# Router logits computed from the fp32 transposed activations with column-tiled fp32 matmuls, replacing the hi/lo float32r split

A Trainium2 kernel in raw Bass, reviewed for correctness before it was run.

## The reference

~~~python
import numpy as np
import jax
import jax.numpy as jnp
def _softmax(x, axis=-1):
    return jax.nn.softmax(x, axis=axis)
def _gelu(x):
    return jax.nn.gelu(x, approximate=True)
def _silu(x):
    return jax.nn.silu(x)
def _sigmoid(x):
    return jax.nn.sigmoid(x)
def _layernorm(x, axis=-1, eps=1e-05):
    m = jnp.mean(x, axis=axis, keepdims=True)
    v = jnp.var(x, axis=axis, keepdims=True)
    return (x - m) / jnp.sqrt(v + eps)
def _scatter_add(tgt, idx, src, axis=0):
    return tgt.at[idx].add(src)
def _segment_sum(src, seg, n):
    return jax.ops.segment_sum(src, seg, n)
kernel_name = 'mk_adaln_ffn_d1_seqx_r4_23ee62'
def setup_inputs(seed: int=0):
    np.random.seed(seed)
    _w = jnp.asarray
    def _rec_inputs():
        import jax
        import jax.numpy as jnp
        _rk = jax.random.key(seed)
        x = -0.0003929 + 0.9999 * jax.random.normal(jax.random.fold_in(_rk, 1), (2, 1024, 256), jnp.float32)
        _lenS = 1024 - jax.random.randint(jax.random.fold_in(_rk, 7), (2,), 0, max(1, 1024 // 4) + 1, jnp.int32)
        _lenS2 = 1024 - jax.random.randint(jax.random.fold_in(_rk, 8), (2,), 0, max(1, 1024 // 4) + 1, jnp.int32)
        cond_256 = -0.0209273 + 1.04763 * jax.random.normal(jax.random.fold_in(_rk, 11), (2, 64), jnp.float32)
        return (x, cond_256)
    x, cond_256 = _rec_inputs()
    def _L0_cond_setup():
        import jax, jax.numpy as jnp
        import numpy as np
        EPS = 1e-08
        def hamilton(q1, q2):
            w1, x1, y1, z1 = (q1[..., i, :] for i in range(4))
            w2, x2, y2, z2 = (q2[..., i, :] for i in range(4))
            w = w1 * w2 - x1 * x2 - y1 * y2 - z1 * z2
            x = w1 * x2 + x1 * w2 + y1 * z2 - z1 * y2
            y = w1 * y2 - x1 * z2 + y1 * w2 + z1 * x2
            z = w1 * z2 + x1 * y2 - y1 * x2 + z1 * w2
            return jnp.stack([w, x, y, z], axis=-2)
        def _normalize(q):
            return q / jnp.sqrt(jnp.sum(q * q, axis=0, keepdims=True) + EPS)
        key = jax.random.key(seed)
        k1, k2, k3, k4 = jax.random.split(key, 4)
        B, T, d_model = (4, 1024, 256)
        quat_dim = d_model // 4
        x = jax.random.normal(k1, (B, T, d_model), dtype=jnp.float32)
        q_left = jax.random.normal(k2, (4, quat_dim), dtype=jnp.float32)
        q_right = jax.random.normal(k3, (4, quat_dim), dtype=jnp.float32)
        spectral_gate = jax.random.uniform(k4, (1, 1, 1, quat_dim), dtype=jnp.float32)
        return {'x': x, 'q_left': q_left, 'q_right': q_right, 'spectral_gate': spectral_gate}
    _L0_cond_all = _L0_cond_setup()
    _L0_cond_in = {k: v for k, v in _L0_cond_all.items() if k in ('q_right', 'spectral_gate')}
    del _L0_cond_all
    def _L0_ffn_setup():
        import jax, jax.numpy as jnp
        import numpy as np
        E = 8
        key = jax.random.key(seed)
        k0, k1, k2, k3 = jax.random.split(key, 4)
        B, S, H, F = (4, 1024, 256, 1024)
        x = jax.random.normal(k0, (B, S, H), jnp.float32)
        Wr = jax.random.normal(k1, (E, H), jnp.float32) * 0.02
        W1 = jax.random.normal(k2, (E, H, F), jnp.float32) * 0.02
        b1 = jnp.zeros((E, F), jnp.float32)
        W2 = jax.random.normal(k3, (E, F, H), jnp.float32) * 0.02
        b2 = jnp.zeros((E, H), jnp.float32)
        return {'x': x, 'Wr': Wr, 'W1': W1, 'b1': b1, 'W2': W2, 'b2': b2}
    _L0_ffn_all = _L0_ffn_setup()
    _L0_ffn_in = {k: v for k, v in _L0_ffn_all.items() if k in ('Wr', 'W1', 'b1', 'W2', 'b2')}
    del _L0_ffn_all
    return {'x': x, 'cond_256': cond_256, 'L0_cond_q_right': _L0_cond_in['q_right'], 'L0_cond_spectral_gate': _L0_cond_in['spectral_gate'], 'L0_ffn_Wr': _L0_ffn_in['Wr'], 'L0_ffn_W1': _L0_ffn_in['W1'], 'L0_ffn_b1': _L0_ffn_in['b1'], 'L0_ffn_W2': _L0_ffn_in['W2'], 'L0_ffn_b2': _L0_ffn_in['b2']}
def reference(x, cond_256, L0_cond_q_right, L0_cond_spectral_gate, L0_ffn_Wr, L0_ffn_W1, L0_ffn_b1, L0_ffn_W2, L0_ffn_b2):
    import jax
    import jax.numpy as jnp
    def _L0_cond_ref(x, q_left, q_right, spectral_gate):
        import jax, jax.numpy as jnp
        import numpy as np
        EPS = 1e-08
        def hamilton(q1, q2):
            w1, x1, y1, z1 = (q1[..., i, :] for i in range(4))
            w2, x2, y2, z2 = (q2[..., i, :] for i in range(4))
            w = w1 * w2 - x1 * x2 - y1 * y2 - z1 * z2
            x = w1 * x2 + x1 * w2 + y1 * z2 - z1 * y2
            y = w1 * y2 - x1 * z2 + y1 * w2 + z1 * x2
            z = w1 * z2 + x1 * y2 - y1 * x2 + z1 * w2
            return jnp.stack([w, x, y, z], axis=-2)
        def _normalize(q):
            return q / jnp.sqrt(jnp.sum(q * q, axis=0, keepdims=True) + EPS)
        B, T, d_model = x.shape
        quat_dim = d_model // 4
        x_quat = x.reshape(B, T, 4, quat_dim)
        x_spectral = jnp.fft.fft(x_quat, axis=1)
        x_filtered = jnp.fft.ifft(x_spectral * spectral_gate, axis=1).real.astype(x.dtype)
        q_left_n = _normalize(q_left)
        q_right_n = _normalize(q_right)
        conj_sign = jnp.array([1.0, -1.0, -1.0, -1.0], dtype=x.dtype)[:, None]
        q_right_conj = q_right_n * conj_sign
        x_right = hamilton(x_filtered, q_right_conj)
        x_rotated = hamilton(q_left_n, x_right)
        return x_rotated.reshape(B, T, d_model)
    def _L0_ffn_ref(x, Wr, W1, b1, W2, b2):
        import jax, jax.numpy as jnp
        import numpy as np
        E = 8
        B, S, H = x.shape
        xf = x.reshape(-1, H)
        probs = jax.nn.softmax(xf @ Wr.T, axis=-1)
        eid = E - 1
        h = jax.nn.gelu(xf @ W1[eid] + b1[eid], approximate=False)
        y = (h @ W2[eid] + b2[eid]) * probs[:, eid:eid + 1]
        return y.reshape(B, S, H)
    x = x + _L0_ffn_ref(_L0_cond_ref(x, cond_256, L0_cond_q_right, L0_cond_spectral_gate), L0_ffn_Wr, L0_ffn_W1, L0_ffn_b1, L0_ffn_W2, L0_ffn_b2)
    return x
_drawn_inputs = setup_inputs
def setup_inputs(seed=0):
    import zlib
    import numpy as np
    out = dict(_drawn_inputs(seed))
    spreads = {'L0_ffn_b1': (0.0, 0.8), 'L0_ffn_b2': (0.0, 0.613)}
    factors = {'cond_256': 4.916,
     'L0_cond_q_right': 4.464,
     'L0_cond_spectral_gate': 7.619,
     'L0_ffn_Wr': 8.0,
     'L0_ffn_W1': 4.579,
     'L0_ffn_W2': 4.243}
    for name, (base, spread) in spreads.items():
        noise = np.random.default_rng([zlib.crc32(name.encode()), seed]).standard_normal(out[name].shape)
        drawn = base * np.exp(spread * noise) if base else spread * noise
        out[name] = jnp.asarray(drawn.astype(out[name].dtype))
    for name, factor in factors.items():
        out[name] = (out[name] * factor).astype(out[name].dtype)
    return out
~~~

## The kernel before

This version passed the check below.

~~~python
from contextlib import ExitStack
import numpy as np
import concourse.bass as bass
from concourse import mybir
F32 = mybir.dt.float32
F32R = mybir.dt.float32r
ALU = mybir.AluOpType
ACT = mybir.ActivationFunctionType
AX = mybir.AxisListType
P = 128
EPS = 1e-8
def rotation_terms():
    w, x, y, z = range(4)
    B = [[(w, 1), (x, 1), (y, 1), (z, 1)],
         [(x, -1), (w, 1), (z, -1), (y, 1)],
         [(y, -1), (z, 1), (w, 1), (x, -1)],
         [(z, -1), (y, -1), (x, 1), (w, 1)]]
    J = [[0, -1, -1, -1], [1, 0, -1, 1], [1, 1, 0, -1], [1, -1, 1, 0]]
    component = np.zeros((4, 4, 4), int)
    sign = np.zeros((4, 4, 4), np.float32)
    for o in range(4):
        for c in range(4):
            terms = [B[o][c]] + [(B[k][c][0], J[o][k] * B[k][c][1]) for k in range(4) if k != o]
            for t, (q, s) in enumerate(terms):
                component[o, c, t], sign[o, c, t] = q, s
    return component, sign
def adaln_ffn(nc, x, small, W1_first, W1_rest, W2, b2, out):
    n_batch, n_seq, C = x.shape
    F = W1_first.shape[2] + W1_rest.shape[2]
    LANES = C // 4
    BLOCK = 512
    N_BLOCKS = n_batch * n_seq // BLOCK
    LAST = N_BLOCKS - 1
    TT = BLOCK // P
    SQ = 32
    QUADS = P // SQ
    KC = C // P
    FT = F // P
    SLOTS = 4
    LAG = 2
    N_QUAT = 4 + 16 + 1
    NE = (small.shape[1] - KC * N_QUAT - 16 - FT) // KC
    WARM_UP = 7
    CHUNK = 2 * P
    N_CHUNKS = F // CHUNK
    W2_TILES = 2
    assert C == KC * P == CHUNK and KC == 2 and FT == 2 * N_CHUNKS and N_CHUNKS == 4
    x_blocks = x.rearrange("a (b p j) c -> (a b) p j c", p=P, j=TT)
    x_squares = x.rearrange("a (b t n) (q c) -> (a b) q t n c", t=SQ, n=QUADS * TT, q=QUADS)
    out_blocks = out.rearrange("a (b p j) c -> (a b) p j c", p=P, j=TT)
    with ExitStack() as ctx:
        def sb(name, shape, dt=F32):
            return ctx.enter_context(nc.sbuf_tensor(name, shape, dt))
        def sem(name):
            return ctx.enter_context(nc.semaphore(name))
        ident = sb("ident", [P, P])
        lane_eye = sb("lane_eye", [P, SQ])
        AT_SIGNS = KC * N_QUAT
        AT_ROUTER = AT_SIGNS + 16
        AT_B1 = AT_ROUTER + KC * NE
        quats = sb("quats", [P, AT_B1 + FT])
        lane_quats = quats[:, 0:AT_SIGNS].rearrange("p (k n) -> p k n", k=KC)
        left_terms = lane_quats[:, :, 0:4]
        right_terms = lane_quats[:, :, 4:20]
        gate = lane_quats[:, :, 20:21]
        signs = quats[:, AT_SIGNS:AT_ROUTER]
        wr_cols = quats[:, AT_ROUTER:AT_B1].rearrange("p (k e) -> p k e", k=KC)
        b1_cols = quats[:, AT_B1:]
        squares = sb("squares", [P, KC, 2 + 1 + 4 + 1])
        norms = sb("norms", [P, 2, KC])
        inv_norms = sb("inv_norms", [P, 2, KC])
        minus_half = sb("minus_half", [P, 2, KC])
        signed = sb("signed", [P, KC, 16])
        terms = sb("terms", [P, KC * 4, 4])
        M = sb("M", [P, KC, 4])
        gated = sb("gated", [P, KC, 4])
        R_raw = sb("R_raw", [P, KC * 4, SQ])
        inv_both = sb("inv_both", [P, KC])
        R = sb("R", [P, KC * 4, SQ])
        w1_raw = sb("w1_raw", [P, KC, F])
        b2_all = sb("b2_all", [P, C])
        w2 = sb("w2", [P, FT, C])
        w1_hi = sb("w1_hi", [P, KC, F], F32R)
        w1_lo = sb("w1_lo", [P, KC, F], F32R)
        wr_hi_lo = sb("wr_hi_lo", [P, KC, QUADS, SQ], F32R)
        w2_parts = sb("w2_parts", [P, FT, 2, C], F32R)
        x_in = sb("x_in", [P, TT, C])
        x_sq = sb("x_sq", [P, QUADS * TT, LANES])
        xT = sb("xT", [P, KC, BLOCK])
        xT_hi = [sb(f"xT_hi{i}", [P, KC, BLOCK], F32R) for i in range(2)]
        xT_lo = [sb(f"xT_lo{i}", [P, KC, BLOCK], F32R) for i in range(2)]
        h_all = sb("h_all", [P, SLOTS, BLOCK])
        h_hi = sb("h_hi", [P, SLOTS, BLOCK], F32R)
        h_lo = sb("h_lo", [P, SLOTS, BLOCK], F32R)
        logits_hi_lo = sb("logits_hi_lo", [P, TT, SQ])
        logits = sb("logits", [P, TT, NE])
        logit_max = sb("logit_max", [P, TT])
        shifted = sb("shifted", [P, TT, NE])
        e_const = sb("e_const", [P, 1])
        exps = sb("exps", [P, TT, NE])
        exp_sum = sb("exp_sum", [P, TT])
        inv_sum = sb("inv_sum", [P, TT])
        prob = sb("prob", [P, TT])
        rest = sb("rest", [P, TT, C])
        part = sb("part", [P, TT, C])
        y = sb("y", [P, TT, C])
        warm = sb("warm", [P, P])
        gelu_scratch = sb("gelu_scratch", [P, 1])
        acc = [ctx.enter_context(nc.psum_tensor(f"acc{j}", [P, 512], F32)) for j in range(TT)]
        acc_high = [bank[:, 0:C] for bank in acc]
        acc_low = [bank[:, C:2 * C] for bank in acc]
        pre = [ctx.enter_context(nc.psum_tensor(f"pre{i}", [P, 512], F32)) for i in range(2)]
        lT_bank = ctx.enter_context(nc.psum_tensor("lT_bank", [P, 512], F32))
        extra = ctx.enter_context(nc.psum_tensor("extra", [P, 512], F32))
        logitsT = lT_bank[:, :].rearrange("p (j s t) -> p j s t", j=TT, s=QUADS)
        HALF = BLOCK // 2
        xT_ps = [bank[:, :].rearrange("p (k t) -> p k t", k=KC) for bank in acc[2:]]
        wr_ps = extra[:, 0:KC * NE].rearrange("p (k e) -> p k e", k=KC)
        first_fold_banks = [bank[:, 0:CHUNK] for bank in acc[:KC]]
        fold_banks = [None] + [bank[:, :].rearrange("p (k f) -> p k f", k=KC) for bank in (lT_bank, extra, acc[3])]
        q_loaded = sem("q_loaded")
        first_x_loaded = [sem(f"first_x_loaded{i}") for i in range(2)]
        w1_loaded = [sem(f"w1_loaded{i}") for i in range(2)]
        w2_loaded = [sem(f"w2_loaded{i}") for i in range(FT // W2_TILES)]
        b2_loaded = sem("b2_loaded")
        x_loaded = sem("x_loaded")
        x_sq_loaded = sem("x_sq_loaded")
        stored = sem("stored")
        warm_zeroed = sem("warm_zeroed")
        zeroed = sem("zeroed")
        ident_ready = sem("ident_ready")
        consts_ready = sem("consts_ready")
        wr_padded = sem("wr_padded")
        step = sem("step")
        norms_ready = sem("norms_ready")
        inv_norms_ready = sem("inv_norms_ready")
        R_raw_ready = sem("R_raw_ready")
        R_ready = sem("R_ready")
        folded = sem("folded")
        wr_folded = sem("wr_folded")
        wr_hi_ready = sem("wr_hi_ready")
        wr_lo_ready = sem("wr_lo_ready")
        w1_first_hi_ready = sem("w1_first_hi_ready")
        w1_first_lo_ready = sem("w1_first_lo_ready")
        w1_hi_ready = sem("w1_hi_ready")
        w1_lo_ready = sem("w1_lo_ready")
        w2_hi_ready = sem("w2_hi_ready")
        w2_lo_ready = sem("w2_lo_ready")
        first_x_turned = sem("first_x_turned")
        x_turned = sem("x_turned")
        xT_hi_ready = sem("xT_hi_ready")
        xT_lo_ready = sem("xT_lo_ready")
        logitsT_done = sem("logitsT_done")
        logits_turned = sem("logits_turned")
        logits_summed = sem("logits_summed")
        max_ready = sem("max_ready")
        shifted_ready = sem("shifted_ready")
        exps_ready = sem("exps_ready")
        sum_ready = sem("sum_ready")
        inv_sum_ready = sem("inv_sum_ready")
        prob_ready = sem("prob_ready")
        rest_ready = sem("rest_ready")
        pre_done = sem("pre_done")
        h_hi_ready = sem("h_hi_ready")
        h_ready = sem("h_ready")
        h_lo_ready = sem("h_lo_ready")
        acc_done = sem("acc_done")
        tile_done = sem("tile_done")
        part_ready = sem("part_ready")
        y_ready = sem("y_ready")
        block = ctx.enter_context(nc.Block())
        def chunk(i):
            return slice(i * CHUNK, (i + 1) * CHUNK)
        def store(engine, j):
            engine.wait_ge(y_ready, TT * LAST + j + 1)
            engine.dma_start(out_blocks[LAST, :, j, :], y[:, j, :]).then_inc(stored, 16)
        @block.sync
        def _(sp):
            sp.dma_start(w1_raw[:, :, chunk(0)], W1_first).then_inc(w1_loaded[0], 16)
            for i in range(2):
                tiles = slice(i * TT // 2, (i + 1) * TT // 2)
                sp.dma_start(x_in[:, tiles, :], x_blocks[0, :, tiles, :]).then_inc(first_x_loaded[i], 16)
            sp.dma_start(w1_raw[:, :, CHUNK:], W1_rest).then_inc(w1_loaded[1], 16)
            for i in range(FT // W2_TILES):
                tiles = slice(i * W2_TILES, (i + 1) * W2_TILES)
                sp.dma_start(w2[:, tiles, :], W2[i]).then_inc(w2_loaded[i], 16)
            def load_squares(b):
                for q in range(QUADS):
                    sp.dma_start(x_sq[q * SQ:(q + 1) * SQ, :, :], x_squares[b, q]).then_inc(x_sq_loaded, 16)
            load_squares(1)
            sp.dma_start(b2_all[:, :], b2.to_broadcast([P, C])).then_inc(b2_loaded, 16)
            for b in range(N_BLOCKS):
                if b > 0:
                    sp.wait_ge(y_ready, TT * b)
                    sp.dma_start(out_blocks[b - 1], y[:, :, :]).then_inc(stored, 16)
                if b + 2 < N_BLOCKS:
                    sp.wait_ge(x_turned, KC * (b + 1))
                    load_squares(b + 2)
                if b < LAST:
                    sp.wait_ge(rest_ready, TT * (b + 1))
                    sp.dma_start(x_in[:, :, :], x_blocks[b + 1]).then_inc(x_loaded, 16)
            for j in range(0, TT, 2):
                store(sp, j)
            sp.wait_ge(stored, 16 * (LAST + TT))
        @block.gpsimd
        def _(pool):
            nc.gpsimd.memset(ident[:, :], 0.0).then_inc(zeroed, 1)
            pool.wait_ge(zeroed, 1)
            nc.gpsimd.affine_select(out=ident[:, :], in_=ident[:, :], compare_op=ALU.not_equal, fill=1.0,
                                    base=0, pattern=[[-1, P]], channel_multiplier=1).then_inc(ident_ready, 1)
            nc.gpsimd.memset(minus_half[:, :, :], -0.5).then_inc(consts_ready, 1)
            nc.gpsimd.memset(e_const[:, :], float(np.e)).then_inc(consts_ready, 1)
            nc.gpsimd.memset(wr_hi_lo[:, :, :, :].bitcast(F32), 0.0).then_inc(wr_padded, 1)
            pool.wait_ge(consts_ready, 2)
            pool.wait_ge(norms_ready, 2)
            nc.gpsimd.tensor_tensor(inv_norms[:, :, :], norms[:, :, :], minus_half[:, :, :],
                                    ALU.pow).then_inc(inv_norms_ready, 1)
            for b in range(N_BLOCKS):
                pool.wait_ge(max_ready, b + 1)
                nc.gpsimd.tensor_tensor(shifted[:, :, :], logits[:, :, :],
                                        logit_max[:, :].unsqueeze(2).to_broadcast([P, TT, NE]),
                                        ALU.subtract).then_inc(shifted_ready, 1)
                pool.wait_ge(shifted_ready, b + 1)
                nc.gpsimd.tensor_tensor(exps[:, :, :], e_const[:, :].unsqueeze(2).to_broadcast([P, TT, NE]),
                                        shifted[:, :, :], ALU.pow).then_inc(exps_ready, 1)
        @block.scalar
        def _(act):
            act.dma_start(quats[:, :], small).then_inc(q_loaded, 16)
            act.wait_ge(warm_zeroed, 1)
            nc.scalar.activation(gelu_scratch[:, :], warm[:, 0:1], ACT.Gelu)
            def split_x(b, k):
                act.wait_ge(x_turned, KC * (b - 1) + k + 1)
                nc.scalar.activation(xT_hi[b % 2][:, k, :], xT[:, k, :], ACT.Copy).then_inc(xT_hi_ready, 1)
            def split_first_x(half):
                act.wait_ge(first_x_turned, half + 1)
                nc.scalar.activation(xT_hi[0][:, :, half * HALF:(half + 1) * HALF], xT_ps[half],
                                     ACT.Copy).then_inc(xT_hi_ready, 1)
            def split_w1(i):
                act.wait_ge(folded, KC * (i + 1))
                nc.scalar.activation(w1_hi[:, :, chunk(i)], fold_banks[i], ACT.Copy).then_inc(w1_hi_ready, 1)
            def split_router():
                act.wait_ge(wr_folded, 1)
                act.wait_ge(wr_padded, 1)
                nc.scalar.activation(wr_hi_lo[:, :, :, 0:NE],
                                     wr_ps.unsqueeze(2).to_broadcast([P, KC, QUADS, NE]),
                                     ACT.Copy).then_inc(wr_hi_ready, 1)
            def gelu(b, f):
                act.wait_ge(pre_done, FT * b + f + 1)
                if f >= SLOTS:
                    act.wait_ge(acc_done, (FT - 1) * b + f + 1 - SLOTS)
                elif b > 0 and f == SLOTS - 1:
                    act.wait_ge(tile_done, TT * b)
                elif b > 0:
                    act.wait_ge(acc_done, (FT - 1) * (b - 1) + FT + f + 1 - SLOTS)
                s = f % SLOTS
                nc.scalar.activation(h_hi[:, s, :], pre[f % 2][:, :], ACT.Gelu,
                                     bias=b1_cols[:, f:f + 1]).then_inc(h_hi_ready, 1)
                if b == 0 and f == 0:
                    split_w1(1)
                nc.scalar.activation(h_all[:, s, :], pre[f % 2][:, :], ACT.Gelu,
                                     bias=b1_cols[:, f:f + 1]).then_inc(h_ready, 1)
            for half in range(2):
                split_first_x(half)
            split_router()
            for b in range(N_BLOCKS):
                for f in range(FT):
                    gelu(b, f)
                    if b == 0 and f == 0:
                        split_w1(2)
                        split_w1(3)
                    if f == 4 and b < LAST:
                        for k in range(KC):
                            split_x(b + 1, k)
            for j in range(1, TT, 2):
                store(act, j)
        @block.vector
        def _(dve):
            nc.vector.memset(warm[:, :], 0.0).then_inc(warm_zeroed, 1)
            nc.vector.memset(squares[:, :, :], EPS).then_inc(step, 1)
            dve.wait_ge(ident_ready, 1)
            nc.vector.tensor_reduce(lane_eye[:, :], ident[:, :].rearrange("p (o l) -> p l o", l=SQ),
                                    AX.X, ALU.add).then_inc(step, 1)
            dve.wait_ge(q_loaded, 16)
            dve.wait_ge(step, 2)
            nc.vector.tensor_tensor(squares[:, :, 0:2], left_terms[:, :, 0:2], left_terms[:, :, 0:2],
                                    ALU.mult).then_inc(step, 1)
            nc.vector.tensor_tensor(squares[:, :, 3:7], right_terms[:, :, ::4], right_terms[:, :, ::4],
                                    ALU.mult).then_inc(step, 1)
            nc.vector.tensor_tensor(signed[:, :, :], right_terms, signs.unsqueeze(1).to_broadcast([P, KC, 16]),
                                    ALU.mult).then_inc(step, 1)
            dve.wait_ge(step, 4)
            nc.vector.tensor_reduce(norms[:, 0, :], squares[:, :, 0:3], AX.X, ALU.add).then_inc(norms_ready, 1)
            nc.vector.tensor_reduce(norms[:, 1, :], squares[:, :, 3:8], AX.X, ALU.add).then_inc(norms_ready, 1)
            dve.wait_ge(step, 5)
            for k in range(KC):
                nc.vector.tensor_tensor(terms[:, 4 * k:4 * k + 4, :],
                                        signed[:, k, :].rearrange("p (c t) -> p c t", t=4),
                                        left_terms[:, k, :].unsqueeze(1).to_broadcast([P, 4, 4]),
                                        ALU.mult).then_inc(step, 1)
            dve.wait_ge(step, 7)
            nc.vector.tensor_reduce(M[:, :, :].rearrange("p k c -> p (k c)"), terms[:, :, :],
                                    AX.X, ALU.add).then_inc(step, 1)
            dve.wait_ge(step, 8)
            nc.vector.tensor_tensor(gated[:, :, :], M[:, :, :], gate.to_broadcast([P, KC, 4]),
                                    ALU.mult).then_inc(step, 1)
            dve.wait_ge(step, 9)
            nc.vector.tensor_tensor(R_raw[:, :, :], lane_eye[:, :].unsqueeze(1).to_broadcast([P, KC * 4, SQ]),
                                    gated[:, :, :].rearrange("p k c -> p (k c)").unsqueeze(2)
                                    .to_broadcast([P, KC * 4, SQ]), ALU.mult).then_inc(R_raw_ready, 1)
            dve.wait_ge(inv_norms_ready, 1)
            nc.vector.tensor_tensor(inv_both[:, :], inv_norms[:, 0, :], inv_norms[:, 1, :],
                                    ALU.mult).then_inc(step, 1)
            dve.wait_ge(R_raw_ready, 1)
            dve.wait_ge(step, 10)
            for k in range(KC):
                mine = slice(4 * k, 4 * k + 4)
                nc.vector.tensor_scalar(R[:, mine, :], R_raw[:, mine, :], inv_both[:, k:k + 1], None,
                                        ALU.mult).then_inc(R_ready, 1)
            def split_x(b, k):
                dve.wait_ge(xT_hi_ready, KC * b + k + 1)
                nc.vector.tensor_tensor(xT_lo[b % 2][:, k, :], xT[:, k, :],
                                        xT_hi[b % 2][:, k, :].bitcast(F32), ALU.subtract).then_inc(xT_lo_ready, 1)
            def split_first_x(half):
                tokens = slice(half * HALF, (half + 1) * HALF)
                dve.wait_ge(xT_hi_ready, half + 1)
                nc.vector.tensor_tensor(xT_lo[0][:, :, tokens], xT_ps[half], xT_hi[0][:, :, tokens].bitcast(F32),
                                        ALU.subtract).then_inc(xT_lo_ready, 1)
            def first_w1_high(k):
                dve.wait_ge(folded, k + 1)
                nc.vector.tensor_scalar(w1_hi[:, k, chunk(0)], first_fold_banks[k], inv_both[:, k:k + 1], None,
                                        ALU.mult).then_inc(w1_first_hi_ready, 1)
            def first_w1_low(k):
                dve.wait_ge(w1_first_hi_ready, k + 1)
                nc.vector.scalar_tensor_tensor(
                    out=w1_lo[:, k, chunk(0)], in0=first_fold_banks[k], scalar=inv_both[:, k:k + 1],
                    in1=w1_hi[:, k, chunk(0)].bitcast(F32), op0=ALU.mult,
                    op1=ALU.subtract).then_inc(w1_first_lo_ready, 1)
            def split_w1(i):
                dve.wait_ge(w1_hi_ready, i)
                nc.vector.tensor_tensor(w1_lo[:, :, chunk(i)], fold_banks[i], w1_hi[:, :, chunk(i)].bitcast(F32),
                                        ALU.subtract).then_inc(w1_lo_ready, 1)
            def split_router():
                dve.wait_ge(wr_hi_ready, 1)
                nc.vector.tensor_tensor(wr_hi_lo[:, :, :, NE:2 * NE],
                                        wr_ps.unsqueeze(2).to_broadcast([P, KC, QUADS, NE]),
                                        wr_hi_lo[:, :, :, 0:NE].bitcast(F32), ALU.subtract).then_inc(wr_lo_ready, 1)
            def split_w2(i):
                tiles = slice(i * W2_TILES, (i + 1) * W2_TILES)
                dve.wait_ge(w2_loaded[i], 16)
                nc.vector.tensor_copy(w2_parts[:, tiles, 0, :], w2[:, tiles, :]).then_inc(w2_hi_ready, 1)
                dve.wait_ge(w2_hi_ready, i + 1)
                nc.vector.tensor_tensor(w2_parts[:, tiles, 1, :], w2[:, tiles, :],
                                        w2_parts[:, tiles, 0, :].bitcast(F32), ALU.subtract).then_inc(w2_lo_ready, 1)
            def turn_x(b):
                dve.wait_ge(x_sq_loaded, 16 * QUADS * b)
                for k in range(KC):
                    nc.vector.transpose(xT[:, k, :].rearrange("p (j t s) -> p j s t", j=TT, s=QUADS),
                                        x_sq[:, :, k::KC].rearrange("p (s j) c -> p j s c", j=TT)
                                        ).then_inc(x_turned, 1)
            def low_hidden(b, f):
                s = f % SLOTS
                dve.wait_ge(h_ready, FT * b + f + 1)
                nc.vector.tensor_tensor(h_lo[:, s, :], h_all[:, s, :], h_hi[:, s, :].bitcast(F32),
                                        ALU.subtract).then_inc(h_lo_ready, 1)
            def logits_of(b):
                dve.wait_ge(logitsT_done, b + 1)
                for s in range(QUADS):
                    rows = slice(s * SQ, (s + 1) * SQ)
                    nc.vector.transpose(logits_hi_lo[rows, :, :], logitsT[rows, :, s, :]).then_inc(logits_turned, 1)
                dve.wait_ge(logits_turned, QUADS * (b + 1))
                nc.vector.tensor_reduce(logits[:, :, :],
                                        logits_hi_lo[:, :, 0:2 * NE].rearrange("p j (h e) -> p j e h", h=2),
                                        AX.X, ALU.add).then_inc(logits_summed, 1)
                dve.wait_ge(logits_summed, b + 1)
                nc.vector.tensor_reduce(logit_max[:, :], logits[:, :, :], AX.X, ALU.max).then_inc(max_ready, 1)
            def probability(b):
                dve.wait_ge(exps_ready, b + 1)
                nc.vector.tensor_reduce(exp_sum[:, :], exps[:, :, :], AX.X, ALU.add).then_inc(sum_ready, 1)
                dve.wait_ge(sum_ready, b + 1)
                nc.vector.reciprocal(inv_sum[:, :], exp_sum[:, :]).then_inc(inv_sum_ready, 1)
                dve.wait_ge(inv_sum_ready, b + 1)
                nc.vector.tensor_tensor(prob[:, :], exps[:, :, NE - 1], inv_sum[:, :], ALU.mult).then_inc(prob_ready, 1)
                dve.wait_ge(prob_ready, b + 1)
            def bias_and_x(b, j):
                if b == 0:
                    dve.wait_ge(b2_loaded, 16)
                    dve.wait_ge(first_x_loaded[j * 2 // TT], 16)
                else:
                    dve.wait_ge(x_loaded, 16 * b)
                nc.vector.scalar_tensor_tensor(
                    out=rest[:, j, :], in0=b2_all[:, :], scalar=prob[:, j:j + 1], in1=x_in[:, j, :],
                    op0=ALU.mult, op1=ALU.add).then_inc(rest_ready, 1)
            def finish(b):
                if b > 0:
                    dve.wait_ge(stored, 16 * b)
                dve.wait_ge(rest_ready, TT * (b + 1))
                for j in range(TT):
                    dve.wait_ge(tile_done, TT * b + j + 1)
                    more = rest
                    if b < LAST:
                        nc.vector.scalar_tensor_tensor(
                            out=part[:, j, :], in0=acc_low[j], scalar=prob[:, j:j + 1], in1=rest[:, j, :],
                            op0=ALU.mult, op1=ALU.add).then_inc(part_ready, 1)
                        dve.wait_ge(part_ready, TT * b + j + 1)
                        more = part
                    nc.vector.scalar_tensor_tensor(
                        out=y[:, j, :], in0=acc_high[j], scalar=prob[:, j:j + 1], in1=more[:, j, :],
                        op0=ALU.mult, op1=ALU.add).then_inc(y_ready, 1)
            for k in range(KC):
                first_w1_high(k)
            for k in range(KC):
                first_w1_low(k)
            for half in range(2):
                split_first_x(half)
            split_router()
            split_w2(0)
            split_w1(1)
            for b in range(N_BLOCKS):
                if b > 0:
                    finish(b - 1)
                low_hidden(b, 0)
                if b == 0:
                    split_w1(2)
                    split_w1(3)
                    low_hidden(b, 1)
                    split_w2(1)
                    logits_of(b)
                else:
                    logits_of(b)
                    low_hidden(b, 1)
                low_hidden(b, 2)
                if b == 0:
                    split_w2(2)
                    low_hidden(b, 3)
                if b < LAST:
                    turn_x(b + 1)
                if b == 0:
                    split_w2(3)
                else:
                    low_hidden(b, 3)
                low_hidden(b, 4)
                if b < LAST:
                    for k in range(KC):
                        split_x(b + 1, k)
                probability(b)
                bias_and_x(b, 0)
                bias_and_x(b, 1)
                low_hidden(b, 5)
                bias_and_x(b, 2)
                bias_and_x(b, 3)
                low_hidden(b, 6)
                low_hidden(b, 7)
            finish(LAST)
        @block.tensor
        def _(pe):
            pe.wait_ge(warm_zeroed, 1)
            for _ in range(WARM_UP):
                nc.tensor.matmul(lT_bank[:, 0:P], warm[:, :], warm[:, :], start=True, stop=True)
            def fold(i):
                pe.wait_ge(w1_loaded[min(i, 1)], 16)
                if i == 2:
                    pe.wait_ge(wr_lo_ready, 1)
                elif i == 3:
                    pe.wait_ge(xT_lo_ready, 2)
                for k in range(KC):
                    nc.tensor.matmul(first_fold_banks[k] if i == 0 else fold_banks[i][:, k, :],
                                     (R_raw if i == 0 else R)[:, 4 * k:4 * k + 4, :], w1_raw[:, k, chunk(i)],
                                     start=True, stop=True).then_inc(folded, 1)
            def fold_router():
                pe.wait_ge(R_ready, KC)
                for k in range(KC):
                    last = nc.tensor.matmul(wr_ps[:, k, :], R[:, 4 * k:4 * k + 4, :], wr_cols[:, k, :],
                                            start=True, stop=True)
                last.then_inc(wr_folded, 1)
            def router(b):
                if b == 0:
                    pe.wait_ge(wr_lo_ready, 1)
                    pe.wait_ge(w1_lo_ready, 1)
                else:
                    pe.wait_ge(logits_turned, QUADS * b)
                pe.wait_ge(xT_lo_ready, KC * (b + 1))
                for k in range(KC):
                    for part_of_x in (xT_hi, xT_lo):
                        last = nc.tensor.matmul(lT_bank[:, :], wr_hi_lo[:, k, :, :], part_of_x[b % 2][:, k, :],
                                                start=(k == 0 and part_of_x is xT_hi),
                                                stop=(k == KC - 1 and part_of_x is xT_lo))
                last.then_inc(logitsT_done, 1)
            def opening():
                def products(w, part_of_x, half, f, ends=False):
                    tokens = slice(half * HALF, (half + 1) * HALF)
                    for k in range(KC):
                        last = nc.tensor.matmul(pre[f][:, tokens], w[:, k, f * P:(f + 1) * P], part_of_x[0][:, k, tokens],
                                                start=(w is w1_hi and part_of_x is xT_hi and half == 0 and k == 0),
                                                stop=(ends and k == KC - 1), skip_group_check=True)
                    return last
                pe.wait_ge(w1_first_hi_ready, KC)
                for half in range(2):
                    pe.wait_ge(xT_hi_ready, half + 1)
                    for f in range(2):
                        products(w1_hi, xT_hi, half, f)
                    if half == 0:
                        pe.wait_ge(w1_first_lo_ready, KC)
                    for f in range(2):
                        products(w1_lo, xT_hi, half, f)
                for f in range(2):
                    for half in range(2):
                        pe.wait_ge(xT_lo_ready, half + 1)
                        last = products(w1_hi, xT_lo, half, f, ends=True)
                    last.then_inc(pre_done, 1)
            def first_product(b, f):
                if b == 0 and f % 2 == 0:
                    pe.wait_ge(w1_lo_ready, f // 2)
                pe.wait_ge(h_ready, FT * b + f - 1)
                bank = pre[f % 2]
                cols = slice(f * P, (f + 1) * P)
                hi, lo = xT_hi[b % 2], xT_lo[b % 2]
                steps = [(w1_hi, hi, 0), (w1_hi, lo, 0), (w1_hi, hi, 1), (w1_hi, lo, 1), (w1_lo, hi, 0), (w1_lo, hi, 1)]
                for n, (w, part_of_x, k) in enumerate(steps):
                    last = nc.tensor.matmul(bank[:, :], w[:, k, cols], part_of_x[:, k, :],
                                            start=(n == 0), stop=(n == len(steps) - 1))
                last.then_inc(pre_done, 1)
            def high(b, f, j):
                rows = h_hi[:, f % SLOTS, j * P:(j + 1) * P]
                if b < LAST:
                    nc.tensor.matmul(acc[j][:, :], rows, w2_parts[:, f, :, :], start=(f == 0), stop=False)
                else:
                    nc.tensor.matmul(acc_high[j], rows, w2_parts[:, f, 0, :], start=(f == 0), stop=False)
                    nc.tensor.matmul(acc_high[j], rows, w2_parts[:, f, 1, :], start=False, stop=False)
            def low(b, f, j):
                return nc.tensor.matmul(acc_high[j], h_lo[:, f % SLOTS, j * P:(j + 1) * P], w2_parts[:, f, 0, :],
                                        start=False, stop=(f == FT - 1))
            def second_product(b, f):
                if b == 0 and f % W2_TILES == 0:
                    pe.wait_ge(w2_lo_ready, f // W2_TILES + 1)
                pe.wait_ge(h_hi_ready, FT * b + f + 1)
                if f == FT - 1:
                    pe.wait_ge(h_lo_ready, FT * b + f + 1)
                    for j in range(TT):
                        high(b, f, j)
                        low(b, f, j).then_inc(tile_done, 1)
                    return
                for j in range(TT):
                    if f == 0 and b == 0 and j == 3:
                        pe.wait_ge(w1_lo_ready, 3)
                    if f == 0 and b > 0:
                        pe.wait_ge(y_ready, TT * (b - 1) + j + 1)
                    high(b, f, j)
                pe.wait_ge(h_lo_ready, FT * b + f + 1)
                for j in range(TT):
                    last = low(b, f, j)
                last.then_inc(acc_done, 1)
            pe.wait_ge(R_raw_ready, 1)
            fold(0)
            pe.wait_ge(ident_ready, 1)
            channels = x_in[:, :, :].rearrange("p j (m k) -> p j k m", k=KC)
            for half in range(2):
                pe.wait_ge(first_x_loaded[half], 16)
                for k in range(KC):
                    for j in range(TT // 2):
                        last = nc.tensor.transpose(xT_ps[half][:, k, j * P:(j + 1) * P],
                                                   channels[:, half * TT // 2 + j, k], ident[:, :])
                last.then_inc(first_x_turned, 1)
            fold_router()
            opening()
            for i in range(1, N_CHUNKS):
                fold(i)
            for b in range(N_BLOCKS):
                for f in range(FT):
                    if b > 0 or f > 1:
                        first_product(b, f)
                    if b == 0 and f == LAG:
                        router(0)
                    if b > 0 and f == 0:
                        second_product(b - 1, FT - 1)
                    if f >= LAG:
                        second_product(b, f - LAG)
                second_product(b, FT - 2)
                if b < LAST:
                    router(b + 1)
            second_product(LAST, FT - 1)
def kernel(**inputs):
    import concourse.bacc as _bacc
    from concourse.bass_utils import run_bass_kernel_spmd as _run
    q_right = np.asarray(inputs["L0_cond_q_right"])
    n_quat, lanes = q_right.shape
    n_experts, hidden = inputs["L0_ffn_b1"].shape
    component, sign = rotation_terms()
    by_lane = [np.reshape(a, (-1, lanes // 2, 2)) for a in
               (inputs["cond_256"], q_right, inputs["L0_cond_spectral_gate"])]
    left, right, gate = [a.transpose(1, 2, 0) for a in by_lane]
    quat_rows = np.concatenate([np.concatenate(
        [left[:, :, [0, 1, 1, 1]], right[:, :, component[o].reshape(16)], gate], axis=2) for o in range(n_quat)])
    sign_rows = np.repeat(sign.reshape(n_quat, 16), lanes // 2, axis=0)
    router = np.reshape(np.transpose(inputs["L0_ffn_Wr"]), (P, -1))
    b1 = np.reshape(inputs["L0_ffn_b1"][n_experts - 1], (-1, P)).T
    W1 = np.reshape(inputs["L0_ffn_W1"][n_experts - 1], (P, 2, hidden))
    W2 = np.reshape(inputs["L0_ffn_W2"][n_experts - 1], (-1, 2, P, W1.shape[0] * 2)).transpose(0, 2, 1, 3)
    arrays = {
        "x": inputs["x"],
        "small": np.concatenate([quat_rows.reshape(P, -1), sign_rows, router, b1], axis=1),
        "W1_first": W1[:, :, :2 * P],
        "W1_rest": W1[:, :, 2 * P:],
        "W2": W2,
        "b2": inputs["L0_ffn_b2"][n_experts - 1:],
    }
    arrays = {name: np.ascontiguousarray(a) for name, a in arrays.items()}
    nc = _bacc.Bacc("TRN2", target_bir_lowering=False, num_devices=1)
    args = [nc.dram_tensor(f"in_{name}", a.shape, mybir.dt.from_np(a.dtype), kind="ExternalInput").ap()
            for name, a in arrays.items()]
    out = nc.dram_tensor("out", arrays["x"].shape, F32, kind="ExternalOutput").ap()
    adaln_ffn(nc, *args, out)
    r = _run(nc, [{f"in_{name}": a for name, a in arrays.items()}], core_ids=[0])
    return r.results[0]["out"]
~~~

## The change

The router drops its hi/lo weight and activation split and multiplies the full fp32 `xT` by a zero-padded fp32 weight `wr_wide`. Each 32-token group gets its own 32-column tile of the array, so the four quadrants of `lT_bank` hold only the 128 columns that the logit transposes need. The first block's `xT`, formerly left in PSUM, is copied to SBUF by ScalarE. This removes the vector-engine router split and the reduction that summed the two logit halves.

~~~diff
--- before.py
+++ after.py
@@ -81,9 +81,9 @@
         b2_all = sb("b2_all", [P, C])
         w2 = sb("w2", [P, FT, C])
         w1_hi = sb("w1_hi", [P, KC, F], F32R)
         w1_lo = sb("w1_lo", [P, KC, F], F32R)
-        wr_hi_lo = sb("wr_hi_lo", [P, KC, QUADS, SQ], F32R)
+        wr_wide = sb("wr_wide", [P, KC, SQ])
         w2_parts = sb("w2_parts", [P, FT, 2, C], F32R)
         x_in = sb("x_in", [P, TT, C])
         x_sq = sb("x_sq", [P, QUADS * TT, LANES])
         xT = sb("xT", [P, KC, BLOCK])
@@ -91,10 +91,10 @@
         xT_lo = [sb(f"xT_lo{i}", [P, KC, BLOCK], F32R) for i in range(2)]
         h_all = sb("h_all", [P, SLOTS, BLOCK])
         h_hi = sb("h_hi", [P, SLOTS, BLOCK], F32R)
         h_lo = sb("h_lo", [P, SLOTS, BLOCK], F32R)
-        logits_hi_lo = sb("logits_hi_lo", [P, TT, SQ])
-        logits = sb("logits", [P, TT, NE])
+        logits_wide = sb("logits_wide", [P, TT, SQ])
+        logits = logits_wide[:, :, 0:NE]
         logit_max = sb("logit_max", [P, TT])
         shifted = sb("shifted", [P, TT, NE])
         e_const = sb("e_const", [P, 1])
         exps = sb("exps", [P, TT, NE])
@@ -111,9 +111,9 @@
         acc_low = [bank[:, C:2 * C] for bank in acc]
         pre = [ctx.enter_context(nc.psum_tensor(f"pre{i}", [P, 512], F32)) for i in range(2)]
         lT_bank = ctx.enter_context(nc.psum_tensor("lT_bank", [P, 512], F32))
         extra = ctx.enter_context(nc.psum_tensor("extra", [P, 512], F32))
-        logitsT = lT_bank[:, :].rearrange("p (j s t) -> p j s t", j=TT, s=QUADS)
+        logitsT = lT_bank[:, 0:P].rearrange("p (j t) -> p j t", j=TT)
         HALF = BLOCK // 2
         xT_ps = [bank[:, :].rearrange("p (k t) -> p k t", k=KC) for bank in acc[2:]]
         wr_ps = extra[:, 0:KC * NE].rearrange("p (k e) -> p k e", k=KC)
         first_fold_banks = [bank[:, 0:CHUNK] for bank in acc[:KC]]
@@ -137,10 +137,10 @@
         R_raw_ready = sem("R_raw_ready")
         R_ready = sem("R_ready")
         folded = sem("folded")
         wr_folded = sem("wr_folded")
-        wr_hi_ready = sem("wr_hi_ready")
-        wr_lo_ready = sem("wr_lo_ready")
+        wr_ready = sem("wr_ready")
+        xT_copied = sem("xT_copied")
         w1_first_hi_ready = sem("w1_first_hi_ready")
         w1_first_lo_ready = sem("w1_first_lo_ready")
         w1_hi_ready = sem("w1_hi_ready")
         w1_lo_ready = sem("w1_lo_ready")
@@ -151,9 +151,8 @@
         xT_hi_ready = sem("xT_hi_ready")
         xT_lo_ready = sem("xT_lo_ready")
         logitsT_done = sem("logitsT_done")
         logits_turned = sem("logits_turned")
-        logits_summed = sem("logits_summed")
         max_ready = sem("max_ready")
         shifted_ready = sem("shifted_ready")
         exps_ready = sem("exps_ready")
         sum_ready = sem("sum_ready")
@@ -209,16 +208,16 @@
             nc.gpsimd.affine_select(out=ident[:, :], in_=ident[:, :], compare_op=ALU.not_equal, fill=1.0,
                                     base=0, pattern=[[-1, P]], channel_multiplier=1).then_inc(ident_ready, 1)
             nc.gpsimd.memset(minus_half[:, :, :], -0.5).then_inc(consts_ready, 1)
             nc.gpsimd.memset(e_const[:, :], float(np.e)).then_inc(consts_ready, 1)
-            nc.gpsimd.memset(wr_hi_lo[:, :, :, :].bitcast(F32), 0.0).then_inc(wr_padded, 1)
+            nc.gpsimd.memset(wr_wide[:, :, :], 0.0).then_inc(wr_padded, 1)
             pool.wait_ge(consts_ready, 2)
             pool.wait_ge(norms_ready, 2)
             nc.gpsimd.tensor_tensor(inv_norms[:, :, :], norms[:, :, :], minus_half[:, :, :],
                                     ALU.pow).then_inc(inv_norms_ready, 1)
             for b in range(N_BLOCKS):
                 pool.wait_ge(max_ready, b + 1)
-                nc.gpsimd.tensor_tensor(shifted[:, :, :], logits[:, :, :],
+                nc.gpsimd.tensor_tensor(shifted[:, :, :], logits,
                                         logit_max[:, :].unsqueeze(2).to_broadcast([P, TT, NE]),
                                         ALU.subtract).then_inc(shifted_ready, 1)
                 pool.wait_ge(shifted_ready, b + 1)
                 nc.gpsimd.tensor_tensor(exps[:, :, :], e_const[:, :].unsqueeze(2).to_broadcast([P, TT, NE]),
@@ -237,14 +236,15 @@
                                      ACT.Copy).then_inc(xT_hi_ready, 1)
             def split_w1(i):
                 act.wait_ge(folded, KC * (i + 1))
                 nc.scalar.activation(w1_hi[:, :, chunk(i)], fold_banks[i], ACT.Copy).then_inc(w1_hi_ready, 1)
-            def split_router():
+            def take_router():
                 act.wait_ge(wr_folded, 1)
                 act.wait_ge(wr_padded, 1)
-                nc.scalar.activation(wr_hi_lo[:, :, :, 0:NE],
-                                     wr_ps.unsqueeze(2).to_broadcast([P, KC, QUADS, NE]),
-                                     ACT.Copy).then_inc(wr_hi_ready, 1)
+                nc.scalar.activation(wr_wide[:, :, 0:NE], wr_ps, ACT.Copy).then_inc(wr_ready, 1)
+            def copy_first_x(half):
+                nc.scalar.activation(xT[:, :, half * HALF:(half + 1) * HALF], xT_ps[half],
+                                     ACT.Copy).then_inc(xT_copied, 1)
             def gelu(b, f):
                 act.wait_ge(pre_done, FT * b + f + 1)
                 if f >= SLOTS:
                     act.wait_ge(acc_done, (FT - 1) * b + f + 1 - SLOTS)
@@ -260,9 +260,11 @@
                 nc.scalar.activation(h_all[:, s, :], pre[f % 2][:, :], ACT.Gelu,
                                      bias=b1_cols[:, f:f + 1]).then_inc(h_ready, 1)
             for half in range(2):
                 split_first_x(half)
-            split_router()
+            take_router()
+            for half in range(2):
+                copy_first_x(half)
             for b in range(N_BLOCKS):
                 for f in range(FT):
                     gelu(b, f)
                     if b == 0 and f == 0:
@@ -338,13 +340,8 @@
             def split_w1(i):
                 dve.wait_ge(w1_hi_ready, i)
                 nc.vector.tensor_tensor(w1_lo[:, :, chunk(i)], fold_banks[i], w1_hi[:, :, chunk(i)].bitcast(F32),
                                         ALU.subtract).then_inc(w1_lo_ready, 1)
-            def split_router():
-                dve.wait_ge(wr_hi_ready, 1)
-                nc.vector.tensor_tensor(wr_hi_lo[:, :, :, NE:2 * NE],
-                                        wr_ps.unsqueeze(2).to_broadcast([P, KC, QUADS, NE]),
-                                        wr_hi_lo[:, :, :, 0:NE].bitcast(F32), ALU.subtract).then_inc(wr_lo_ready, 1)
             def split_w2(i):
                 tiles = slice(i * W2_TILES, (i + 1) * W2_TILES)
                 dve.wait_ge(w2_loaded[i], 16)
                 nc.vector.tensor_copy(w2_parts[:, tiles, 0, :], w2[:, tiles, :]).then_inc(w2_hi_ready, 1)
@@ -365,15 +362,11 @@
             def logits_of(b):
                 dve.wait_ge(logitsT_done, b + 1)
                 for s in range(QUADS):
                     rows = slice(s * SQ, (s + 1) * SQ)
-                    nc.vector.transpose(logits_hi_lo[rows, :, :], logitsT[rows, :, s, :]).then_inc(logits_turned, 1)
+                    nc.vector.transpose(logits_wide[rows, :, :], logitsT[rows, :, :]).then_inc(logits_turned, 1)
                 dve.wait_ge(logits_turned, QUADS * (b + 1))
-                nc.vector.tensor_reduce(logits[:, :, :],
-                                        logits_hi_lo[:, :, 0:2 * NE].rearrange("p j (h e) -> p j e h", h=2),
-                                        AX.X, ALU.add).then_inc(logits_summed, 1)
-                dve.wait_ge(logits_summed, b + 1)
-                nc.vector.tensor_reduce(logit_max[:, :], logits[:, :, :], AX.X, ALU.max).then_inc(max_ready, 1)
+                nc.vector.tensor_reduce(logit_max[:, :], logits, AX.X, ALU.max).then_inc(max_ready, 1)
             def probability(b):
                 dve.wait_ge(exps_ready, b + 1)
                 nc.vector.tensor_reduce(exp_sum[:, :], exps[:, :, :], AX.X, ALU.add).then_inc(sum_ready, 1)
                 dve.wait_ge(sum_ready, b + 1)
@@ -411,9 +404,8 @@
             for k in range(KC):
                 first_w1_low(k)
             for half in range(2):
                 split_first_x(half)
-            split_router()
             split_w2(0)
             split_w1(1)
             for b in range(N_BLOCKS):
                 if b > 0:
@@ -458,11 +450,12 @@
                 nc.tensor.matmul(lT_bank[:, 0:P], warm[:, :], warm[:, :], start=True, stop=True)
             def fold(i):
                 pe.wait_ge(w1_loaded[min(i, 1)], 16)
                 if i == 2:
-                    pe.wait_ge(wr_lo_ready, 1)
+                    pe.wait_ge(wr_ready, 1)
                 elif i == 3:
                     pe.wait_ge(xT_lo_ready, 2)
+                    pe.wait_ge(xT_copied, 2)
                 for k in range(KC):
                     nc.tensor.matmul(first_fold_banks[k] if i == 0 else fold_banks[i][:, k, :],
                                      (R_raw if i == 0 else R)[:, 4 * k:4 * k + 4, :], w1_raw[:, k, chunk(i)],
                                      start=True, stop=True).then_inc(folded, 1)
@@ -473,18 +466,20 @@
                                             start=True, stop=True)
                 last.then_inc(wr_folded, 1)
             def router(b):
                 if b == 0:
-                    pe.wait_ge(wr_lo_ready, 1)
+                    pe.wait_ge(wr_ready, 1)
+                    pe.wait_ge(xT_copied, 2)
                     pe.wait_ge(w1_lo_ready, 1)
                 else:
                     pe.wait_ge(logits_turned, QUADS * b)
-                pe.wait_ge(xT_lo_ready, KC * (b + 1))
+                    pe.wait_ge(x_turned, KC * b)
+                tokens = xT[:, :, :].rearrange("p k (j s t) -> p k s j t", j=TT, s=QUADS)
                 for k in range(KC):
-                    for part_of_x in (xT_hi, xT_lo):
-                        last = nc.tensor.matmul(lT_bank[:, :], wr_hi_lo[:, k, :, :], part_of_x[b % 2][:, k, :],
-                                                start=(k == 0 and part_of_x is xT_hi),
-                                                stop=(k == KC - 1 and part_of_x is xT_lo))
+                    for s in range(QUADS):
+                        last = nc.tensor.matmul(lT_bank[s * SQ:(s + 1) * SQ, 0:P], wr_wide[:, k, :],
+                                                tokens[:, k, s, :, :], start=(k == 0), stop=(k == KC - 1),
+                                                tile_position=(0, s * SQ))
                 last.then_inc(logitsT_done, 1)
             def opening():
                 def products(w, part_of_x, half, f, ends=False):
                     tokens = slice(half * HALF, (half + 1) * HALF)
~~~

## The check

The check is the build for the chip, then a run in the instruction-level simulator with its race detector on. The run must end, and the outputs must be finite and agree with the reference within bounds. The ways it can end:

A. it passes
B. a data race: two accesses to the same memory (SBUF, PSUM or DRAM) that nothing orders, a PSUM bank conflict among them
C. a semaphore race: a wait that different increments can meet, or an increment or clear that is not ordered with a wait and can change what the wait sees
D. deadlock or hang: instructions wait on each other for ever, whether the build finds the cycle, the simulator stops, or the run times out
E. NaN or inf turns up in an output or on the way
F. wrong values: finite, but they differ from the reference by more than the check allows
G. a read of memory that was never written or still holds another tile's data, or an access out of bounds
H. the build refuses the kernel: no space, an operand or instruction that the hardware rules do not allow, or a check of the builder such as low-precision accumulation
I. the chip stops the program with an error

## The review, before the run

Sizes: four blocks of 512 tokens, KC=2, TT=4, QUADS=4, SQ=32, NE=8, FT=8.

**xT, now also read by PE.**
- Block 0: ACT writes it in `copy_first_x` (two increments), and `router(0)` has `pe.wait_ge(xT_copied, 2)`.
- Later blocks: DVE writes it in `turn_x(b)`, and the router waits `x_turned >= KC * b`, that is 2, 4, 6. These are exactly the totals after `turn_x(1..3)`.
- Overwrite: `turn_x(b+1)` follows `logits_of(b)` on DVE in both branches. That waits `logitsT_done >= b + 1`, set by the router's last matmul. This also orders ACT's block-0 copy before `turn_x(1)`.

**The removed `xT_lo_ready` wait.** It also protected `first_product(b, 0)` for b>0.
- `second_product(b-1, 6)` precedes it on PE and waits `h_lo_ready >= 8(b-1)+7`, which is `low_hidden(b-1, 6)`. DVE issues both `split_x(b, k)` before that.
- For `xT_hi`, DVE's split waited on `xT_hi_ready`. ACT's `split_x(b, k)` also precedes `gelu(b-1, 6)`, which `h_ready >= 8b-1` covers.
- This relies on in-order completion within an engine. The passing version did too: `low_hidden` reads `h_hi` after waiting only on `h_ready`.

**wr_wide.** Pool zeroes it, ACT waits `wr_padded` and fills 0:NE, and PE waits `wr_ready`. All 32 columns are initialised. `fold(2)` reuses `extra` after `wr_ready`; DVE no longer reads `wr_ps` in that bank.

**lT_bank.** `router(0)` waits `w1_lo_ready >= 1`, so both readers of `fold_banks[1]` are done. Later trips wait `logits_turned >= 4b`, matching four transposes per block.

**acc[2] and acc[3] (`xT_ps`).** `fold(3)` waits for both `xT_lo_ready` 2 and `xT_copied` 2, so PE overwrites neither bank early. `second_product(0, 0)` comes later in PE order.

**Least trusted place.** `copy_first_x(half)` reads `xT_ps[half]` on ACT while DVE's `split_first_x(half)` may read the same bank. DVE waits only for `xT_hi_ready`, and nothing orders the copy against it. The Trainium skill's PSUM page says two engines reading one bank and quadrant together can collide on silicon. Both accesses are reads, so an ordinary data-race rule finds no conflict; a detector treating any two-engine bank access as a conflict would report it. The earlier version always had DVE wait for ACT's read of a shared bank, so it does not settle which rule applies.

**Accumulation groups.** Four groups are open at once in one bank: k=0 starts s=0..3, then k=1 finishes them. Outputs lie at partitions 0, 32, 64 and 96. The same PSUM page gives a start's clearing range as one bank times the written quadrants, so the groups are independent. With M=32, each quadrant is fully written.

**Operands.** `tile_position=(0, s * SQ)` agrees with the stationary start partition 0 and the output start partition. Both inputs are F32. The moving operand is [128, 4, 32] and the output [32, 128]; `w2_parts[:, f, :, :]` already fed a flat output. Fp32 with a 32-column tile is new here, leaving some build risk.

**Layout.** `xT` column is j*128+p with p=s*32+t. The matmul writes `lT_bank[s*32+e, j*32+t]`, and the transpose yields `logits_wide[s*32+t, j, e]`. The PE transposes of block 0 use the same j, p order and channel 2m+k, so the copy matches `turn_x`.

**logits_wide.** Pool reads it after `max_ready`. DVE rewrites it only after `probability(b)` has waited on `exps_ready`, which follows Pool's subtract.

**Deadlock.** Of PE's work, ACT's copies need only the transposes and `wr_folded`, both before the PE waits on them. `x_turned` for block b+1 needs nothing from `router(b+1)`.

**Numerics.** Fp32 products replace split float32r products; no precision is lost.

Chances: A 0.61, B 0.24, C 0.01, D 0.02, E 0.01, F 0.04, G 0.01, H 0.05, I 0.01.

Forecast: A

## The result

The version failed with a data race.

~~~text
PsumBankConflict: PSUM bank conflict (core 0): Activation READ(acc2) and the earlier DVE READ(acc2) both use PSUM bank 2, partitions 0-31, and nothing orders them: the earlier instruction is DVE instruction #21 and engine Activation is only synchronized with DVE instructions through #16. Two engines may not access one 2048-byte PSUM bank within the same 32-partition quadrant at the same time, reads included and whether or not their bytes overlap (here partitions 0-127 on DVE and 0-127 on Activation): the bank is one single-ported RAM per partition and the hardware does not arbitrate. On trn2 the NEFF runs to completion and NRT reports TRAINIUM_NC_ERROR_TYPE_PSUM_COLLISION (NRT_EXEC_COMPLETED_WITH_ERR, code 1004), a colliding read can return corrupted data and a colliding Activation or DVE write is mostly dropped; measured for every pairing of a PE write, an Activation read or write and a DVE read or write in one block, clean across quadrants and across banks. Order the two with a semaphore wait, or put them on different banks. (neuron-cc's scheduler fences such pairs, in a pass concourse does not run; Tile serializes the accesses to each PSUM bank.)
Prior Instruction I-319 : DVE TensorTensor wait:S[xT_hi_ready]>=1 out=[dt.float32r@xT_lo0_set:[[1024, 128], [512, 2], [1, 256]]] in=[dt.float32@acc2_set:[[512, 128], [1, 512]], dt.float32@xT_hi0_set:[[1024, 128], [512, 2], [1, 256]]] op=AluOpType.subtract  update:S[xT_lo_ready]++1
Current Instruction I-133 : ACT Activation out=[dt.float32@xT_set:[[1024, 128], [512, 2], [1, 256]]] in=[dt.float32@acc2_set:[[512, 128], [1, 512]], 0, 1, 0] func=ActivationFunctionType.Copy  update:S[xT_copied]++1
~~~

## The repair

A later version passed the same check. Against the failing version:

~~~diff
--- before.py
+++ after.py
@@ -242,6 +242,7 @@
                 act.wait_ge(wr_padded, 1)
                 nc.scalar.activation(wr_wide[:, :, 0:NE], wr_ps, ACT.Copy).then_inc(wr_ready, 1)
             def copy_first_x(half):
+                act.wait_ge(xT_lo_ready, half + 1)
                 nc.scalar.activation(xT[:, :, half * HALF:(half + 1) * HALF], xT_ps[half],
                                      ACT.Copy).then_inc(xT_copied, 1)
             def gelu(b, f):
~~~

## Why

The failing lines are the new ScalarE copies. `copy_first_x(half)` runs `nc.scalar.activation(xT[:, :, half * HALF:(half + 1) * HALF], xT_ps[half], ACT.Copy)` with no wait of its own. `xT_ps[0]` is `acc[2]` and `xT_ps[1]` is `acc[3]`.

VectorE reads the same banks in `split_first_x(half)`, which subtracts `xT_hi[0]` from `xT_ps[half]`. That read waits for `dve.wait_ge(xT_hi_ready, half + 1)`, an increment that comes from ScalarE's earlier split of the same half. So VectorE is ordered after ScalarE's first read of the bank.

Nothing orders VectorE's read against ScalarE's second read, the copy. ScalarE runs both splits, then `take_router`, then the copies, and in that stretch it waits on no semaphore raised by `split_first_x`.

The numbers in the message fit this. Counting VectorE instructions from 1:

- #1 to #6 are the two memsets, `lane_eye`, the two `squares` products and `signed`.
- #7 to #12 are the two `norms`, the two `terms`, `M` and `gated`.
- #13 and #14 are `R_raw` and `inv_both`.
- #15 and #16 are the two `R` scalings.
- #17 to #20 are the four first-chunk W1 instructions.
- #21 is `split_first_x(0)`, the printed TensorTensor on `acc2`.

ScalarE knows VectorE only through #16. `take_router` waits on `wr_folded`, and PE raises that after `pe.wait_ge(R_ready, KC)`, whose second increment is #16. Instructions #17 to #21 are invisible to it, so the copy from `acc2` may run while #21 reads the bank.

Both accesses are reads. The message states that reads count, whether or not their bytes overlap, because the bank is one single-ported RAM per partition.

In the version before the change, ScalarE read each of these banks once during the x split, and VectorE waited for that read. The change added a second ScalarE read behind VectorE's without a wait in the other direction. The waits on `xT_copied` in `fold(3)` and `router(0)` guard PE's later use of the bank and of `xT`. They do not order ScalarE against VectorE.

The repair is the single line `act.wait_ge(xT_lo_ready, half + 1)` at the head of `copy_first_x`. VectorE raises `xT_lo_ready` once per `split_first_x`, first for half 0 and then for half 1. A value of 1 means #21 has finished and a value of 2 means the next one has.

Each copy therefore follows VectorE's read of its own bank. While copy 0 reads `acc[2]`, VectorE can be reading `acc[3]`, which is a different bank.

This is a real ordering edge, so it cures the conflict and does not merely quiet the checker. It closes no cycle. `split_first_x` needs only `xT_hi_ready`, raised earlier on ScalarE, and the VectorE instructions before it need PE's first fold, the load of `small`, and Pool's identity and `inv_norms`, none of which waits for the copies.

The repair diff has no other line. With it the check passed, so in that run the column tiling, the fp32 router and the new layout were acceptable as written.

The report names `acc2` only. The same gap for `acc[3]` follows from the code, but the message shows one conflict and no more. A variant with a wait on half 0 alone was not run.

## On a chip

It can do harm on a chip: the Trainium skill's page "PSUM — Partial Sum Buffer" says that ScalarE and VectorE reads overlapping in one bank and quadrant raise PSUM_COLLISION (status 1004) and mostly return wrong data. Wrong values here could enter `xT` or `xT_lo` for the first block. Whether the two reads would overlap in time on silicon in this kernel was not run.

## The review in hindsight

The review found the exact place and the missing order: "nothing orders the copy against it". It then chose A with B at 0.24.

The step that went wrong is the weight given to "Both accesses are reads, so an ordinary data-race rule finds no conflict". The statement is true, and the review named the stricter rule beside it, but the forecast favoured the ordinary rule. The page that the review cited in the same paragraph counts reads against reads, and the list of outcomes names a PSUM bank conflict under B.

The review also noted that the earlier version "always had DVE wait for ACT's read of a shared bank". It took this as leaving the rule unsettled, which was right: VectorE needed that wait in any case, because it subtracts the high part that ScalarE writes.

That no chain ordered the two reads indirectly can be confirmed by counting what ScalarE had waited on: of VectorE's work, `wr_folded` carries nothing newer than `R_ready`, which is raised before `split_first_x` on VectorE.

## What to carry to other kernels

When a change adds a second reader, or a second read, of a PSUM bank on another engine within the same 32-partition quadrant, require a semaphore edge between the two reads just as for a write, because read against read counts as a bank conflict. An existing wait may order only one direction: here VectorE waited for ScalarE's first read, and nothing made ScalarE's second read wait for VectorE. For each new access, list the newest instruction of the other engine that its waits reach, directly or through a third engine, and compare that with the other engine's accesses to the same bank and quadrant: each one should lie at or before that instruction, or itself wait for the new access.
